# A change to a kernel

A Trainium2 kernel in raw Bass. Each change is traced through the code before it is run; then its result is given, and at the end why.

## The inputs

From the reference program:

~~~python
kernel_name = 'mk_decoder_preln_d1_seqx_r8_22faf7'
~~~

The reference program's inputs, by name, type and shape:

~~~text
x: float32 [32, 64, 256]
ctx_2048: float32 [32, 64, 256]
mask_BxSx4224_bf0: bool [32, 64, 528]
L0_attn_W_xy: float32 [512, 256]
L0_attn_ig_w: float32 [16, 16, 16]
L0_attn_ig_b: float32 [16, 16]
L0_attn_ag_w: float32 [16, 16, 16]
L0_attn_ag_b: float32 [16, 16]
L0_attn_a_param: float32 [256]
L0_attn_conv_w: float32 [4, 256]
L0_attn_conv_b: float32 [256]
L0_attn_W_resid: float32 [256, 256]
L0_xattn_wq: float32 [256, 256]
L0_xattn_wk: float32 [256, 256]
L0_xattn_wv: float32 [256, 256]
L0_xattn_wo: float32 [256, 256]
L0_ffn_Wg: float32 [8, 256, 256]
L0_ffn_Wu: float32 [8, 256, 256]
L0_ffn_Wd: float32 [8, 256, 256]
L0_ffn_Wr: float32 [256, 8]
L0_ffn_temperature: float32 [1]
~~~

## The kernel

This version passes the check below. Parts that the changes do not touch are left out, as marked.

~~~python
from contextlib import ExitStack
import concourse.bass as bass
from concourse import mybir
ALU = mybir.AluOpType
ACT = mybir.ActivationFunctionType
AX = mybir.AxisListType
F32 = mybir.dt.float32
F32R = mybir.dt.float32r
P = 128
SEQ = 64
D = 256
C = D // P
BLK = 512
TPB = BLK // P
# ... lines 15 to 23 left out
class Tally:
    def __init__(self, sem, per_block, base=0):
        self.sem, self.per_block, self.base = sem, per_block, base
    def start(self, eng):
        eng.sem_inc(self.sem, self.base)
    def at(self, b, k):
# ... lines 30 to 36 stand in the diff
    E = w_experts.shape[0]
    WE = w_experts.shape[2]
    STEPS = NB
    PAIR = 2 * STEPS
# ... lines 41 to 46 stand in the diff
            return stack.enter_context(nc.sbuf_tensor(name, shape, dt))
        def sem(name):
            return stack.enter_context(nc.semaphore(name))
        def tally(name, per_block):
            return Tally(sem(name), per_block)
        def loop_tally(name, per_step):
            return Tally(sem(name), per_step, base=1)
        x_all = sb("x_all", [P, NT, D])
        x3t_hi = sb("x3t_hi", [P, C, tokens], F32R)
# ... lines 56 to 58 left out
        w_raw = sb("w_raw", [P, WE])
        w_hi = sb("w_hi", [P, 2, WE], F32R)
        w_lo = sb("w_lo", [P, 2, WE], F32R)
        w_xy_hi = sb("w_xy_hi", [P, C, 2 * D], F32R)
        w_xy_lo = sb("w_xy_lo", [P, C, 2 * D], F32R)
        w1 = sb("w1", [P, 2 * C * P + C * D])
        w_gates = w1[:, 0:2 * C * P].rearrange("p (g c n) -> p g c n", g=2, c=C)
        w_resid = w1[:, 2 * C * P:].rearrange("p (k n) -> p k n", k=C)
        w2 = sb("w2", [P, C * D + C * E])
        w_v = w2[:, 0:C * D].rearrange("p (k n) -> p k n", k=C)
        w_r = w2[:, C * D:].rearrange("p (k n) -> p k n", k=C)
# ... lines 70 to 77 stand in the diff
        sp = sb("sp", [P, 5, C])
        temp = sb("temp", [P, 1])
        inv_temp = sb("inv_temp", [P, 1])
        exponent = sb("exponent", [P, TPB])
        earlier = sb("earlier", [P, E, E])
# ... lines 83 to 88 left out
        h_lo = sb("h_lo", [P, 2, C, BLK], F32R)
        x1t_hi, x1t_lo, x2t_hi, x2t_lo = h_hi[:, 0], h_lo[:, 0], h_hi[:, 1], h_lo[:, 1]
        xr_pad = sb("xr_pad", [P, C, SPB, PADDED])
        gelu_y = sb("gelu_y", [P, C, BLK])
        xc = sb("xc", [P, C, BLK])
        sig = sb("sig", [P, 2, C, BLK])
        gated = sb("gated", [P, C, BLK])
        a = sb("a", [P, C, BLK])
        tnh = sb("tnh", [P, C, BLK])
# ... lines 98 to 114 stand in the diff
        gsum, none_in, fsum = (sb(n, [P, TPB]) for n in ("gsum", "none_in", "fsum"))
        above, equal = (probs_t[:, n, :, :].rearrange("p m q -> p (m q)").rearrange("p (t i j) -> p t i j", t=TPB, i=E)
# ... lines 117 to 119 left out
        banks = [stack.enter_context(nc.psum_tensor(f"bank{n}", [P, BLK], F32)) for n in range(8)]
        pT = banks[0:2]
        pA = banks[2:4]
        pB = banks[4:6]
        pS = banks[6:8]
        s_x0 = sem("x_block0_in")
        s_xrest = sem("x_rest_in")
        s_w1 = sem("w1_in")
# ... lines 128 to 141 stand in the diff
        s_landed = sem("raw_weights_in")
        pool_passed = sem("pool_waits_passed")
# ... lines 144 to 150 left out
        tp_taken = tally("probs_t_taken", 2)
# ... lines 152 to 161 left out
        multsq_done = tally("multsq_done", C)
        sqrt_done = tally("sqrt_done", C)
# ... lines 164 to 177 stand in the diff
        exp_done = tally("exp_done", 2)
        sum_done = tally("sum_done", 2)
        pv_done = tally("pv_done", 2)
        x2_done = tally("x2_done", TPB)
        router_done = tally("router_done", 1)
        logits_done = tally("logits_done", 1)
        route_step = tally("route_step", 25)
        route_act = tally("route_act", 3)
        split3 = tally("x3_split", 2 * C)
        gu_done = loop_tally("gate_up_done", C)
        silu_done = loop_tally("silu_done", C)
        hraw_done = loop_tally("h_done", C)
# ... lines 190 to 194 left out
        wlo_done = loop_tally("w_lo_done", 1)
        QKO, EXPERT0 = 0, 1
# ... lines 197 to 204 left out
        block = stack.enter_context(nc.Block())
        @block.sync
# ... lines 207 to 225 stand in the diff
                    .then_inc(s_landed, 16)
            for b in range(NB):
                sp_eng.wait_ge(acc_done.sem, acc_done.at((E - 1) * STEPS + b, TPB))
                sp_eng.dma_start(out_tiles[:, TPB * b:TPB * b + TPB, :],
                                 x_all[:, TPB * b:TPB * b + TPB, :]).then_inc(s_out, 16)
            sp_eng.wait_ge(s_out, 16 * NB)
        @block.gpsimd
        def _(pool):
# ... lines 234 to 240 left out
            def split_landed(landing, n, hi, lo):
                pool.wait_ge(s_landed, landing * 16 + 16)
                pool.sem_inc(pool_passed, 1)
                pool.tensor_copy(hi, w_raw[:, 0:n]).then_inc(whi_done.sem, 1)
                pool.wait_ge(whi_done.sem, whi_done.at(landing, 1))
                pool.tensor_tensor(lo, w_raw[:, 0:n], hi.bitcast(F32), ALU.subtract).then_inc(wlo_done.sem, 1)
# ... lines 247 to 251 left out
            def input_gate(b):
                for c in range(C):
                    pool.wait_ge(conv_step.sem, conv_step.at(b, CW * (c + 1)))
                    pool.wait_ge(gate_taken.sem, gate_taken.at(b, 2 * c + 1))
                    if b > 0:
# ... lines 257 to 272 stand in the diff
                    pool.wait_ge(t_hi[2].sem, t_hi[2].at(b, c + 1))
                    pool.tensor_copy(x3t_hi[:, c, cols], x3t[:, c, :]).then_inc(split3.sem, 1)
                for c in range(C):
                    pool.wait_ge(split3.sem, split3.at(b, c + 1))
                    pool.tensor_tensor(x3t_lo[:, c, cols], x3t[:, c, :], x3t_hi[:, c, cols].bitcast(F32),
                                       ALU.subtract).then_inc(split3.sem, 1)
            def split_h(n, parity):
                for f in range(C):
                    pool.wait_ge(hraw_done.sem, hraw_done.at(n, f + 1))
                    pool.wait_ge(hhi_done.sem, hhi_done.at(n, f + 1))
                    pool.tensor_tensor(h_lo[:, parity, f, :], h_raw[parity][:, f, :],
                                       h_hi[:, parity, f, :].bitcast(F32), ALU.subtract).then_inc(hlo_done.sem, 1)
# ... lines 285 to 289 left out
            pool.memset(earlier[:], 1.0).then_inc(s_const, 1)
            pool.wait_ge(s_const, 3)
# ... lines 292 to 297 stand in the diff
                    inverse_deviation(0, 1)
                if i < NB:
# ... lines 300 to 303 left out
                    split_expert(0, 0)
                if i >= 2:
# ... lines 306 to 316 stand in the diff
                    inverse_deviation(2, i - 1)
            split_h(1, 1)
# ... lines 319 to 329 left out
        def _(act):
            for t in (silu_done, hhi_done):
                t.start(act)
            act.dma_start(vec[:], channel_vecs).then_inc(s_vec, 16)
            act.dma_start(temp[:], temperature.partition_broadcast(P)).then_inc(s_vec, 16)
            act.dma_start(w1[:], w_stage1).then_inc(s_w1, 16)
            act.dma_start(w2[:], w_stage2).then_inc(s_w2, 16)
# ... lines 337 to 339 left out
            act.activation(w_xy_hi[:].rearrange("p k n -> p (k n)"), w_raw[:, 0:C * 2 * D], ACT.Copy).then_inc(s_wxy_hi, 1)
            def copy_out(b, psum, dst, ready, k, taken):
                act.wait_ge(ready.sem, ready.at(b, k + 1))
                act.activation(dst, psum, ACT.Copy).then_inc(taken.sem, 1)
# ... lines 344 to 349 stand in the diff
                    act.wait_ge(conv_step.sem, conv_step.before(b))
                for c in range(C):
                    copy_out(b, pA[c][:].rearrange("p (s t) -> p s t", s=SPB), xr_pad[:, c, :, CW - 1:PADDED],
                             xr_done, c, xr_taken)
            def gelus(b):
                if b > 0:
                    act.wait_ge(scan_step.sem, scan_step.before(b))
# ... lines 357 to 359 left out
            def sigmoids(b, c):
                if b > 0:
                    act.wait_ge(gated_done.sem, gated_done.before(b))
# ... lines 363 to 366 left out
            def decays(b):
                act.wait_ge(s_setup, SETUP_STEPS)
                if b > 0:
                    act.wait_ge(scan_step.sem, scan_step.before(b))
# ... lines 371 to 381 left out
            def roots(b):
                for c in range(C):
# ... lines 384 to 391 stand in the diff
                    part = probs[SEQ * s:SEQ * s + SEQ, :, :, s, :]
                    act.activation(part, part, ACT.Exp, scale=SCALE).then_inc(exp_done.sem, 1)
            def take_tp(b):
                if b >= 2:
                    act.wait_ge(route_step.sem, route_step.before(b - 1))
                for n in range(2):
                    copy_out(b, pT[n][:].rearrange("p (t k q) -> p t k q", t=2, k=2),
                             probs_t[:, 2 * n:2 * n + 2, :, :], tp_done, n, tp_taken)
            def route_sigmoid(b):
                act.wait_ge(logits_done.sem, logits_done.at(b, 1))
                act.activation(inside[:], inside[:], ACT.Sigmoid).then_inc(route_act.sem, 1)
            def route_exponentials(b):
                act.wait_ge(route_step.sem, route_step.at(b, R_DIST))
                act.activation(golden[:], dist[:], ACT.Exp, scale=-10.0).then_inc(route_act.sem, 1)
                act.activation(fallback[:], dist[:], ACT.Exp, scale=-1.0 / 0.3).then_inc(route_act.sem, 1)
# ... lines 407 to 409 left out
            def round_h(n, parity):
                for f in range(C):
                    act.wait_ge(hraw_done.sem, hraw_done.at(n, f + 1))
                    act.activation(h_hi[:, parity, f, :], h_raw[parity][:, f, :], ACT.Copy).then_inc(hhi_done.sem, 1)
            take_t(0, 0, x1t_hi)
            take_xr(0)
            for i in range(NB + 1):
                if i < NB:
                    sigmoids(i, 0)
                if i >= 1:
# ... lines 420 to 429 stand in the diff
                else:
# ... lines 431 to 456 stand in the diff
                    take_xr(i + 1)
                if i >= 1:
                    exponentials(i - 1)
                if 2 <= i < NB:
                    route_exponentials(i - 2)
# ... lines 462 to 484 stand in the diff
                        silu(pair * PAIR + j, f, j % 2)
                    round_h(pair * PAIR + j, j % 2)
            for n in range((E - 2) * STEPS + LOOPED, E * STEPS):
                for f in range(C):
                    silu(n, f, n % 2)
                round_h(n, n % 2)
        @block.tensor
        def _(pe):
            for t in (gu_done, down_done):
                t.start(pe)
            def product(dst, lhs, rhs, done=None):
                for k in range(C):
                    last = pe.matmul(dst, lhs(k), rhs(k), start=(k == 0), stop=(k == C - 1))
                if done is not None:
                    last.then_inc(done.sem, 1)
            def split_product(dst, lhs_hi, lhs_lo, rhs_hi, rhs_lo, done=None):
                n = 0
                for k in range(C):
                    for p, q in ((lhs_hi, rhs_hi), (lhs_hi, rhs_lo), (lhs_lo, rhs_hi)):
                        last = pe.matmul(dst, p(k), q(k), start=(n == 0), stop=(n == 3 * C - 1))
                        n += 1
                if done is not None:
                    last.then_inc(done.sem, 1)
            def transposes(n, b):
                for c in range(C):
                    for t in range(TPB):
                        if c == 0:
                            pe.wait_ge(ln_done[n].sem, ln_done[n].at(b, t + 1))
                        last = pe.transpose(pT[c][:, P * t:P * t + P], xn[n][:, t, P * c:P * c + P], ident[:])
                    last.then_inc(t_done[n].sem, 1)
# ... lines 515 to 539 left out
            def resid(b):
                pe.wait_ge(scan_step.sem, scan_step.at(b, 4 * C))
                for t in range(TPB):
# ... lines 543 to 546 left out
                    dst = pA[t // 2][:, D * (t % 2):D * (t % 2) + D]
                    product(dst, lambda k: h[:, k, P * t:P * t + P], lambda k: w_resid[:, k, :],
                            resid_done if t % 2 else None)
            def queries(b):
                pe.wait_ge(t_lo[1].sem, t_lo[1].at(b, C))
                if b > 0:
                    pe.wait_ge(v_taken.sem, v_taken.before(b))
                for n in range(C):
                    cols = slice(P * n, P * n + P)
                    split_product(pB[n][:], lambda k: w_q_hi[:, k, cols], lambda k: w_q_lo[:, k, cols],
                                  lambda k: x2t_hi[:, k, :], lambda k: x2t_lo[:, k, :], q_done)
# ... lines 558 to 582 stand in the diff
                    pair = slice(P * t, P * t + P)
                    for m, key in enumerate((ctxt, knt)):
                        at = D * (t % 2) + P * m
                        for k in range(C):
                            last = pe.matmul(pS[t // 2][:, at:at + P], qt[:, k, pair], key[:, k, pair],
                                             start=(k == 0), stop=(k == C - 1))
                    if t % 2:
                        last.then_inc(score_done.sem, 1)
            def probs_transpose(b):
                pe.wait_ge(exp_done.sem, exp_done.at(b, 2))
                for t in range(TPB):
                    for m in range(2):
                        at = D * (t % 2) + P * m
                        last = pe.transpose(pT[t // 2][:, at:at + P],
                                            probs[:, t, m, :, :].rearrange("p s k -> p (s k)"), ident[:])
# ... lines 598 to 615 stand in the diff
            def gate_up(n, j, f):
                par, cols = (j // STEPS) % 2, slice(BLK * (j % STEPS), BLK * (j % STEPS) + BLK)
                for which in range(2):
                    def at(k):
                        start = (which * C + k) * D + P * f
                        return slice(start, start + P)
                    split_product(gu_banks(n, f)[which][:], lambda k: w_hi[:, par, at(k)], lambda k: w_lo[:, par, at(k)],
                                  lambda k: x3t_hi[:, k, cols], lambda k: x3t_lo[:, k, cols],
                                  gu_done if which else None)
            def gate_ups(n, j):
                for f in range(C):
                    pe.wait_ge(hraw_done.sem, hraw_done.at(n - 1, f + 1))
                    gate_up(n, j, f)
            def down(n, j):
                par = (j // STEPS) % 2
                pe.wait_ge(acc_done.sem, acc_done.before(n))
                pe.wait_ge(hlo_done.sem, hlo_done.at(n, C))
                for t in range(TPB):
                    def rows(f):
                        start = (2 * C + f) * D
                        return slice(start, start + D)
                    tile = slice(P * t, P * t + P)
                    split_product(down_bank(t // 2)[:, D * (t % 2):D * (t % 2) + D],
# ... lines 639 to 641 left out
            pe.wait_ge(s_ident, 2)
# ... lines 643 to 656 stand in the diff
                if i >= 1:
                    transposes(1, i - 1)
                if i < NB:
# ... lines 660 to 681 stand in the diff
                if i < NB:
                    resid(i)
# ... lines 684 to 703 stand in the diff
            transposes(2, NB - 1)
            router(NB - 1)
            gate_ups(2, 2)
            down(1, 1)
            pe.wait_ge(split3.sem, split3.at(NB - 1, 2 * C))
            gate_ups(3, 3)
            down(2, 2)
            with pe.Fori(0, E // 2 - 1) as pair:
                for j in range(LOOPED, LOOPED + PAIR):
                    if j % STEPS == 0:
                        pe.wait_ge(wlo_done.sem, wlo_done.at(pair * 2 + (EXPERT0 + j // STEPS), 1))
                    gate_ups(pair * PAIR + j, j)
                    down(pair * PAIR + (j - 1), j - 1)
            for n in range((E - 2) * STEPS + LOOPED, E * STEPS + 1):
                if n < E * STEPS:
                    if n % STEPS == 0:
                        pe.wait_ge(wlo_done.sem, wlo_done.at(EXPERT0 + n // STEPS, 1))
# ... lines 721 to 723 left out
        def _(dve):
            for t in (hraw_done, acc_done):
                t.start(dve)
            def layernorm(n, b):
                if b > 0:
                    dve.wait_ge(t_done[n].sem, t_done[n].before(b))
                if n:
                    dve.wait_ge((x1_done, x2_done)[n - 1].sem, (x1_done, x2_done)[n - 1].at(b, (2, TPB)[n - 1]))
# ... lines 732 to 739 left out
            def normalize(n, b):
                dve.wait_ge(ln_rstd[n].sem, ln_rstd[n].at(b, 1))
                for t in range(TPB):
                    dve.tensor_scalar(xn[n][:, t, :], x_all[:, TPB * b + t, :], mv[:, n, t, 0:1], rstd[:, n, t:t + 1],
                                      ALU.subtract, ALU.mult).then_inc(ln_done[n].sem, 1)
# ... lines 745 to 749 left out
            def conv(b):
                if b > 0:
                    dve.wait_ge(gate_done.sem, gate_done.before(b))
                if b > 0:
                    dve.wait_ge(gated_done.sem, gated_done.before(b))
# ... lines 755 to 772 left out
            def scan(b):
                if b > 0:
                    dve.wait_ge(resid_done.sem, resid_done.before(b))
# ... lines 776 to 794 left out
            def softmax_shift(b):
                def own(n, s):
                    return pS[n][SEQ * s:SEQ * s + SEQ, :].rearrange("p (t m s k) -> p t m s k", t=2, m=2, s=2)[:, :, :, s, :]
                for n in range(2):
                    dve.wait_ge(score_done.sem, score_done.at(b, n + 1))
# ... lines 800 to 802 left out
                for n in range(2):
                    for s in range(2):
                        dve.wait_ge(max_done.sem, max_done.at(b, 2 * n + s + 1))
                        rows = slice(SEQ * s, SEQ * s + SEQ)
                        for u in range(2):
                            t = 2 * n + u
                            ins = dve.tensor_scalar(probs[rows, t, :, s, :], own(n, s)[:, u, :, :],
                                                    smax[rows, t:t + 1], None, ALU.subtract)
                        ins.then_inc(sub_done.sem, 1)
            def softmax_sum(b):
                dve.wait_ge(exp_done.sem, exp_done.at(b, 2))
                dve.tensor_reduce(ssum[:], probs[:].rearrange("p t m s k -> p t (m s k)"), AX.X, ALU.add)\
# ... lines 815 to 820 stand in the diff
                    if t % 2 == 0:
                        dve.wait_ge(pv_done.sem, pv_done.at(b, t // 2 + 1))
                    tile = x_all[:, TPB * b + t, :]
                    dve.scalar_tensor_tensor(out=tile, in0=pS[t // 2][:, D * (t % 2):D * (t % 2) + D],
                                             scalar=sinv[:, t:t + 1], in1=tile, op0=ALU.mult, op1=ALU.add)\
                        .then_inc(x2_done.sem, 1)
            def route_logits(b):
                dve.wait_ge(router_done.sem, router_done.at(b, 1))
                dve.tensor_scalar(inside[:], pS[0][:, 0:TPB * E].rearrange("p (t e) -> p t e", t=TPB),
                                  inv_temp[:, 0:1], None, ALU.mult).then_inc(logits_done.sem, 1)
            def route_distance(b):
                dve.wait_ge(route_act.sem, route_act.at(b, 1))
                dve.tensor_scalar(zone[:], inside[:], GOLDEN_CENTER, None, ALU.subtract).then_inc(route_step.sem, 1)
                dve.wait_ge(route_step.sem, route_step.at(b, 1))
                dve.scalar_tensor_tensor(out=dist[:], in0=zone[:], scalar=-1.0, in1=zone[:], op0=ALU.mult,
                                         op1=ALU.max).then_inc(route_step.sem, 1)
                dve.wait_ge(route_step.sem, route_step.at(b, R_DIST))
                dve.tensor_scalar(zone[:], inside[:], GOLDEN_UPPER, None, ALU.is_le).then_inc(route_step.sem, 1)
                dve.wait_ge(route_step.sem, route_step.at(b, R_DIST + 1))
                dve.scalar_tensor_tensor(out=zone[:], in0=inside[:], scalar=GOLDEN_LOWER, in1=zone[:],
                                         op0=ALU.is_ge, op1=ALU.mult).then_inc(route_step.sem, 1)
            def spread(v):
                return v[:].unsqueeze(2).to_broadcast([P, TPB, E])
            def route_ranks(b):
                done = [R_DIST + 2]
                def step(ins):
                    done[0] += 1
                    ins.then_inc(route_step.sem, 1)
                    dve.wait_ge(route_step.sem, route_step.at(b, done[0]))
                fb_i = fallback[:].unsqueeze(3).to_broadcast([P, TPB, E, E])
                fb_j = fallback[:].unsqueeze(2).to_broadcast([P, TPB, E, E])
                dve.wait_ge(route_act.sem, route_act.at(b, 3))
                dve.wait_ge(route_step.sem, route_step.at(b, R_DIST + 2))
                step(dve.tensor_tensor(golden[:], golden[:], zone[:], ALU.mult))
                step(dve.tensor_reduce(gsum[:], golden[:], AX.X, ALU.add))
                step(dve.tensor_scalar(none_in[:], gsum[:], 1e-8, None, ALU.is_lt))
                step(dve.tensor_tensor(above, fb_j, fb_i, ALU.is_gt))
                step(dve.tensor_tensor(equal, fb_j, fb_i, ALU.is_equal))
                dve.wait_ge(s_const, 5)
                step(dve.tensor_tensor(equal, equal, earlier[:].unsqueeze(1).to_broadcast([P, TPB, E, E]), ALU.mult))
                step(dve.tensor_tensor(above, above, equal, ALU.add))
                step(dve.tensor_reduce(rank[:], above, AX.X, ALU.add))
                step(dve.scalar_tensor_tensor(out=fallback[:], in0=rank[:], scalar=2.0, in1=fallback[:],
                                              op0=ALU.is_lt, op1=ALU.mult))
                assert done[0] == R_RANKED
            def route_weights(b):
                done = [R_RANKED]
                def step(ins):
                    done[0] += 1
                    ins.then_inc(route_step.sem, 1)
                    dve.wait_ge(route_step.sem, route_step.at(b, done[0]))
                step(dve.tensor_reduce(fsum[:], fallback[:], AX.X, ALU.add))
                step(dve.tensor_scalar(fsum[:], fsum[:], 1e-8, None, ALU.max))
                step(dve.reciprocal(fsum[:], fsum[:]))
                step(dve.tensor_tensor(fsum[:], fsum[:], none_in[:], ALU.mult))
                step(dve.tensor_tensor(fallback[:], fallback[:], spread(fsum), ALU.mult))
                step(dve.tensor_scalar(none_in[:], none_in[:], -1.0, 1.0, ALU.mult, ALU.add))
                step(dve.tensor_tensor(golden[:], golden[:], spread(none_in), ALU.mult))
                step(dve.tensor_tensor(golden[:], golden[:], fallback[:], ALU.add))
                step(dve.tensor_reduce(gsum[:], golden[:], AX.X, ALU.add))
                step(dve.tensor_scalar(gsum[:], gsum[:], 1e-8, None, ALU.max))
                step(dve.reciprocal(gsum[:], gsum[:]))
                step(dve.tensor_tensor(combine[:, TPB * b:TPB * b + TPB, :], golden[:], spread(gsum), ALU.mult))
                assert done[0] == route_step.per_block
            def gated_up(n, f, parity):
                dve.wait_ge(silu_done.sem, silu_done.at(n, f + 1))
                dve.wait_ge(gu_done.sem, gu_done.at(n, f + 1))
                dve.tensor_tensor(h_raw[parity][:, f, :], gu_banks(n, f)[1][:], silu_g[:, parity, f, :], ALU.mult)\
                    .then_inc(hraw_done.sem, 1)
            def gated_ups(n, parity):
                dve.wait_ge(hlo_done.sem, hlo_done.before(n - 1))
                for f in range(C):
                    gated_up(n, f, parity)
            def accumulate(n, e, blk):
                dve.wait_ge(acc_done.sem, acc_done.before(n))
                for t in range(TPB):
                    if t % 2 == 0:
                        dve.wait_ge(down_done.sem, down_done.at(n, t // 2 + 1))
                    at = TPB * blk + t
                    weight = combine[:, at, e:e + 1] if isinstance(e, int) else combine[:, at, bass.ds(e, 1)]
                    dve.scalar_tensor_tensor(out=x_all[:, at, :], in0=down_bank(t // 2)[:, D * (t % 2):D * (t % 2) + D],
                                             scalar=weight, in1=x_all[:, at, :], op0=ALU.mult, op1=ALU.add)\
                        .then_inc(acc_done.sem, 1)
# ... lines 904 to 915 left out
            dve.tensor_tensor(w_xy_lo[:].rearrange("p k n -> p (k n)"), w_raw[:, 0:C * 2 * D],
                              w_xy_hi[:].rearrange("p k n -> p (k n)").bitcast(F32), ALU.subtract).then_inc(s_wxy_lo, 1)
# ... lines 918 to 936 left out
            for i in range(NB + 1):
                if i < NB - 1:
                    if i == 0:
# ... lines 940 to 950 stand in the diff
                    multiplier_squared(i)
                if 0 < i < NB - 1:
# ... lines 953 to 966 stand in the diff
                    rest_of_t(0, i + 1, x1t_hi, x1t_lo)
                if 3 <= i < NB:
                    route_ranks(i - 3)
# ... lines 970 to 975 stand in the diff
                    conv(i + 1)
# ... lines 977 to 979 left out
                else:
                    gated_up(0, 1, 0)
                if i >= 1:
                    softmax_sum(i - 1)
# ... lines 984 to 1005 stand in the diff
                    gated_ups(pair * PAIR + j, j % 2)
                    accumulate(pair * PAIR + (j - 1), pair * 2 + (j - 1) // STEPS, (j - 1) % STEPS)
            for n in range((E - 2) * STEPS + LOOPED, E * STEPS + 1):
                if n < E * STEPS:
                    gated_ups(n, n % 2)
                accumulate(n - 1, (n - 1) // STEPS, (n - 1) % STEPS)
def lay_rows(w):
    return w.reshape(2, 128, -1).transpose(1, 0, 2)
def kernel(**inputs):
# ... lines 1015 to 1018 left out
    B, S, d = v["x"].shape
    tokens = B * S
    def block_diagonal(w):
        out = np.zeros((2, 8, 16, 8, 16), w.dtype)
        for n in range(8):
            out[:, n, :, n, :] = w.reshape(2, 8, 16, 16)[:, n]
        return out.reshape(2, 128, 128).transpose(1, 0, 2)
    def flat(*parts):
        return np.ascontiguousarray(np.concatenate([p.reshape(128, -1) for p in parts], axis=1))
    def channels(a):
        return a.reshape(2, 128).T.reshape(128, 2, 1)
# ... lines 1030 to 1036 stand in the diff
    experts = np.stack([v["L0_ffn_Wg"], v["L0_ffn_Wu"], v["L0_ffn_Wd"]], axis=1)
    experts = experts.reshape(experts.shape[0], 3, 2, 128, 256).transpose(0, 3, 1, 2, 4)
# ... lines 1039 to 1044 stand in the diff
        "w_stage1": w_stage1,
        "w_stage2": w_stage2,
        "channel_vecs": vecs,
        "w_experts": np.ascontiguousarray(experts).reshape(experts.shape[0], 128, -1),
        "temperature": np.ascontiguousarray(v["L0_ffn_temperature"]),
# ... lines 1050 to 1056 left out
~~~

## The check

Each version is built for the chip and then run in the instruction-level simulator with its race detector on. The run must end, and the outputs must be finite and agree with the reference within bounds. A version can fail by a data race, a semaphore race, a deadlock, NaN or inf, wrong values, a read of memory that it has not written, or a refusal by the build. The simulator fills memory that was never written with NaN and refuses most reads of bytes that still belong to an earlier tile.

## Change 1, to the kernel above

~~~diff
--- before.py
+++ after.py
@@ -30,7 +30,7 @@
         return b * self.per_block + (k + self.base)
     def before(self, b):
         return self.at(b, 0)
-def decoder_kernel(nc, x, ctx_t, w_xy_d, w_qko_d, w_stage1, w_stage2, channel_vecs, w_experts, temperature, out):
+def decoder_kernel(nc, x, ctx, ctx_t, w_xy_d, w_qko_d, w_stage1, w_stage2, channel_vecs, w_experts, temperature, out):
     tokens = x.shape[0]
     NB = tokens // BLK
     NT = tokens // P
@@ -41,6 +41,7 @@
     EARLY = 2
     LOOPED = 4
     x_tiles = x.rearrange("(t p) d -> p t d", p=P)
+    ctx_tiles = ctx.rearrange("(t p) d -> p t d", p=P)
     out_tiles = out.rearrange("(t p) d -> p t d", p=P)
     with ExitStack() as stack:
         def sb(name, shape, dt=F32):
@@ -70,8 +71,8 @@
         (w_q_hi, w_k_hi, w_o_hi), (w_q_lo, w_k_lo, w_o_lo) = (
             [w[:, 1, C * D * n:C * D * (n + 1)].rearrange("p (k n) -> p k n", k=C) for n in range(3)]
             for w in (w_hi, w_lo))
-        w_vo_hi = sb("w_vo_hi", [P, C, D], F32R)
-        w_vo_lo = sb("w_vo_lo", [P, C, D], F32R)
+        w_v_hi = sb("w_v_hi", [P, C, D], F32R)
+        w_v_lo = sb("w_v_lo", [P, C, D], F32R)
         vec = sb("vec", [P, C, 8])
         decay = sb("decay", [P, C])
         neg_decay = sb("neg_decay", [P, C])
@@ -98,17 +99,17 @@
         mult = sb("mult", [P, C, BLK])
         h = sb("h", [P, C, BLK])
         ctxt = sb("ctxt", [P, C, BLK])
-        ctxt_hi = sb("ctxt_hi", [P, C, BLK], F32R)
-        ctxt_lo = sb("ctxt_lo", [P, C, BLK], F32R)
+        v_ctx = sb("v_ctx", [P, TPB, D])
         qt = sb("qt", [P, C, BLK])
         knt = sb("knt", [P, C, BLK])
-        v_ctx = sb("v_ctx", [P, TPB, D])
         v_new = sb("v_new", [P, TPB, D])
         smax = sb("smax", [P, TPB])
         ssum = sb("ssum", [P, TPB])
         sinv = sb("sinv", [P, TPB])
         probs = sb("probs", [P, TPB, 2, 2, SEQ])
         probs_t = sb("probs_t", [P, TPB, 2, P])
+        ot_hi = sb("ot_hi", [P, C, BLK], F32R)
+        ot_lo = sb("ot_lo", [P, C, BLK], F32R)
         x3t = sb("x3t", [P, C, BLK])
         inside, dist, zone, golden, fallback, rank = (sb(n, [P, TPB, E]) for n in (
             "inside", "dist", "zone", "golden", "fallback", "rank"))
@@ -128,14 +129,14 @@
         s_w2 = sem("w2_in")
         s_vec = sem("vec_in")
         s_out = sem("out_written")
-        s_ctx = sem("ctx_in")
+        s_ctxt = sem("ctx_t_in")
+        s_ctx = sem("ctx_rows_in")
         s_ident = sem("ident_ready")
         s_const = sem("const_ready")
         s_sp_act = sem("softplus_act")
         s_setup = sem("dve_setup")
-        s_wvo = sem("wvo_ready")
-        s_wvo_hi = sem("wvo_hi")
-        s_wvo_lo = sem("wvo_lo")
+        s_wv_hi = sem("w_v_hi_ready")
+        s_wv_lo = sem("w_v_lo_ready")
         s_wxy_in = sem("raw_w_xy_in")
         s_wxy_hi = sem("w_xy_hi")
         s_wxy_lo = sem("w_xy_lo")
@@ -164,14 +165,15 @@
         scan_step = tally("scan_step", 4 * C)
         resid_done = tally("resid_done", 2)
         x1_done = tally("x1_done", 2)
-        ctx_hi = tally("ctx_hi", C)
-        ctx_lo = tally("ctx_lo", C)
+        o_done = tally("o_done", C)
+        o_hi = tally("o_hi", C)
+        o_lo = tally("o_lo", C)
         q_done = tally("q_done", C)
         q_taken = tally("q_taken", C)
         k_done = tally("k_done", C)
         k_taken = tally("k_taken", C)
-        v_done = tally("v_done", 4)
-        v_taken = tally("v_taken", 4)
+        v_done = tally("v_done", 2)
+        v_taken = tally("v_taken", 2)
         score_done = tally("score_done", 2)
         max_done = tally("max_done", 4)
         sub_done = tally("sub_done", 4)
@@ -207,19 +209,18 @@
         def _(sp_eng):
             sp_eng.dma_start(x_all[:, 0:TPB, :], x_tiles[:, 0:TPB, :]).then_inc(s_x0, 16)
             sp_eng.dma_start(w_raw[:, 0:C * 2 * D], w_xy_d).then_inc(s_wxy_in, 16)
-            sp_eng.dma_start(ctxt[:], ctx_t[0]).then_inc(s_ctx, 16)
             sp_eng.dma_start(x_all[:, TPB:, :], x_tiles[:, TPB:, :]).then_inc(s_xrest, 16)
             sp_eng.wait_ge(s_wxy_lo, 1)
             sp_eng.dma_start(w_raw[:], w_qko_d).then_inc(s_landed, 16)
+            sp_eng.dma_start(ctxt[:], ctx_t[0]).then_inc(s_ctxt, 16)
+            sp_eng.dma_start(v_ctx[:], ctx_tiles[:, 0:TPB, :]).then_inc(s_ctx, 16)
             sp_eng.wait_ge(wlo_done.sem, wlo_done.before(EXPERT0))
-            sp_eng.wait_ge(s_wvo, C)
             sp_eng.dma_start(w_raw[:], w_experts[0]).then_inc(s_landed, 16)
             for b in range(1, NB):
-                if b > 0:
-                    sp_eng.wait_ge(ctx_lo.sem, ctx_lo.before(b))
-                if b > 0:
-                    sp_eng.wait_ge(score_done.sem, score_done.before(b))
-                sp_eng.dma_start(ctxt[:], ctx_t[b]).then_inc(s_ctx, 16)
+                sp_eng.wait_ge(score_done.sem, score_done.before(b))
+                sp_eng.dma_start(ctxt[:], ctx_t[b]).then_inc(s_ctxt, 16)
+                sp_eng.wait_ge(o_done.sem, o_done.before(b))
+                sp_eng.dma_start(v_ctx[:], ctx_tiles[:, TPB * b:TPB * b + TPB, :]).then_inc(s_ctx, 16)
             with sp_eng.Fori(1, E) as e:
                 sp_eng.wait_ge(wlo_done.sem, wlo_done.before(EXPERT0 + e))
                 sp_eng.dma_start(w_raw[:], w_experts[bass.ds(e, 1)].rearrange("o p n -> (o p) n"))\
@@ -257,16 +258,6 @@
                         pool.wait_ge(scan_step.sem, scan_step.before(b))
                     pool.tensor_tensor(gated[:, c, :], xc[:, c, :], sig[:, 0, c, :], ALU.mult)\
                         .then_inc(gated_done.sem, 1)
-            def split_ctx(b):
-                pool.wait_ge(s_ctx, 16 * b + 16)
-                if b > 0:
-                    pool.wait_ge(v_done.sem, v_done.at(b - 1, 2))
-                for c in range(C):
-                    pool.tensor_copy(ctxt_hi[:, c, :], ctxt[:, c, :]).then_inc(ctx_hi.sem, 1)
-                for c in range(C):
-                    pool.wait_ge(ctx_hi.sem, ctx_hi.at(b, c + 1))
-                    pool.tensor_tensor(ctxt_lo[:, c, :], ctxt[:, c, :], ctxt_hi[:, c, :].bitcast(F32),
-                                       ALU.subtract).then_inc(ctx_lo.sem, 1)
             def split_x3(b):
                 cols = slice(BLK * b, BLK * b + BLK)
                 for c in range(C):
@@ -292,6 +283,10 @@
             pool.affine_select(out=earlier[:], in_=earlier[:], compare_op=ALU.is_gt, fill=0.0, base=0,
                                pattern=[[1, E], [-1, E]], channel_multiplier=0).then_inc(s_const, 1)
             pool.memset(probs[:], 0.0).then_inc(s_const, 1)
+            pool.wait_ge(s_w2, 16)
+            pool.tensor_copy(w_v_hi[:], w_v[:]).then_inc(s_wv_hi, 1)
+            pool.wait_ge(s_wv_hi, 1)
+            pool.tensor_tensor(w_v_lo[:], w_v[:], w_v_hi[:].bitcast(F32), ALU.subtract).then_inc(s_wv_lo, 1)
             split_landed(QKO, WE, w_hi[:, 1, :], w_lo[:, 1, :])
             for i in range(NB + 1):
                 if i == 0:
@@ -306,11 +301,10 @@
                     split_x3(i - 2)
                 if i < NB:
                     inverse_deviation(1, i)
-                    split_ctx(i)
                 if i == NB:
                     pool.wait_ge(q_done.sem, q_done.at(NB - 1, C))
                     pool.wait_ge(k_done.sem, k_done.at(NB - 1, C))
-                    pool.wait_ge(v_done.sem, v_done.at(NB - 1, 2))
+                    pool.wait_ge(pv_done.sem, pv_done.at(NB - 1, 2))
                     split_expert(1, 1)
                     split_h(0, 0)
                 if i >= 1:
@@ -344,6 +338,10 @@
             def take_t(n, b, dst):
                 for c in range(C):
                     copy_out(b, pT[c][:], dst[:, c, :], t_done[n], c, t_hi[n])
+            def take_x3t(b):
+                if b > 0:
+                    act.wait_ge(split3.sem, split3.before(b))
+                take_t(2, b, x3t)
             def take_xr(b):
                 act.wait_ge(s_const, 2)
                 if b > 0:
@@ -384,8 +382,10 @@
                     act.wait_ge(multsq_done.sem, multsq_done.at(b, c + 1))
                     act.activation(mult[:, c, :], tnh[:, c, :], ACT.Sqrt).then_inc(sqrt_done.sem, 1)
             def take_v(b, n):
-                copy_out(b, pB[n % 2][:].rearrange("p (t d) -> p t d", t=2),
-                         (v_ctx, v_new)[n // 2][:, 2 * (n % 2):2 * (n % 2) + 2, :], v_done, n, v_taken)
+                copy_out(b, pB[n][:].rearrange("p (t d) -> p t d", t=2), v_new[:, 2 * n:2 * n + 2, :], v_done, n, v_taken)
+            def take_o(b):
+                for c in range(C):
+                    copy_out(b, pS[c][:], ot_hi[:, c, :], o_done, c, o_hi)
             def exponentials(b):
                 for s in range(2):
                     act.wait_ge(sub_done.sem, sub_done.at(b, 4))
@@ -420,10 +420,6 @@
                     take_t(1, i - 1, x2t_hi)
                 if i < NB:
                     sigmoids(i, 1)
-                if i == 0:
-                    for k in range(C):
-                        act.wait_ge(s_wvo, k + 1)
-                        act.activation(w_vo_hi[:, k, :], pS[k][:, 0:D], ACT.Copy).then_inc(s_wvo_hi, 1)
                 if i < NB:
                     decays(i)
                     tanhs(i)
@@ -431,26 +427,23 @@
                     silu(0, 0, 0)
                 if i == 0:
                     take_t(0, 1, x1t_hi)
-                if i >= 2:
-                    if i > 2:
-                        act.wait_ge(split3.sem, split3.before(i - 2))
-                    take_t(2, i - 2, x3t)
+                if 2 <= i < NB:
+                    take_x3t(i - 2)
                 if i < NB:
                     roots(i)
                     gelus(i)
                 if i >= 1:
                     for n in range(C):
                         copy_out(i - 1, pB[n][:], qt[:, n, :], q_done, n, q_taken)
-                if i == NB:
-                    route_sigmoid(NB - 2)
-                    route_exponentials(NB - 2)
                 if 0 < i < NB - 1:
                     take_t(0, i + 1, x1t_hi)
                 if i >= 1:
                     for n in range(C):
                         copy_out(i - 1, pS[n][:], knt[:, n, :], k_done, n, k_taken)
+                if i == NB:
+                    take_x3t(NB - 2)
+                if i >= 1:
                     take_v(i - 1, 0)
-                    take_v(i - 1, 1)
                 if 2 <= i < NB:
                     route_sigmoid(i - 2)
                 if i < NB - 1:
@@ -462,23 +455,26 @@
                 if i == NB:
                     silu(0, 1, 0)
                 if i >= 1:
-                    take_v(i - 1, 2)
                     take_tp(i - 1)
-                    take_v(i - 1, 3)
-            round_h(0, 0)
+                    take_v(i - 1, 1)
+                if i == NB:
+                    round_h(0, 0)
+                if i >= 1:
+                    take_o(i - 1)
             silu(1, 0, 1)
             silu(1, 1, 1)
+            route_sigmoid(NB - 2)
             round_h(1, 1)
-            act.wait_ge(split3.sem, split3.before(NB - 1))
-            take_t(2, NB - 1, x3t)
+            take_x3t(NB - 1)
+            route_exponentials(NB - 2)
             silu(2, 0, 0)
             silu(2, 1, 0)
             round_h(2, 0)
-            route_sigmoid(NB - 1)
-            route_exponentials(NB - 1)
             silu(3, 0, 1)
             silu(3, 1, 1)
+            route_sigmoid(NB - 1)
             round_h(3, 1)
+            route_exponentials(NB - 1)
             with act.Fori(0, E // 2 - 1) as pair:
                 for j in range(LOOPED, LOOPED + PAIR):
                     for f in range(C):
@@ -558,25 +554,19 @@
             def keys(b):
                 if b > 0:
                     pe.wait_ge(x2_done.sem, x2_done.before(b))
-                    pe.wait_ge(logits_done.sem, logits_done.before(b))
+                    pe.wait_ge(logits_done.sem, logits_done.before(min(b, NB - 2)))
                 for n in range(C):
                     cols = slice(P * n, P * n + P)
                     split_product(pS[n][:], lambda k: w_k_hi[:, k, cols], lambda k: w_k_lo[:, k, cols],
                                   lambda k: x2t_hi[:, k, :], lambda k: x2t_lo[:, k, :], k_done)
             def values(b, n):
-                if n < 2:
-                    pe.wait_ge(ctx_lo.sem, ctx_lo.at(b, C))
-                    pe.wait_ge(q_taken.sem, q_taken.at(b, n + 1))
-                    hi, lo, w, wl = ctxt_hi, ctxt_lo, w_o_hi, w_o_lo
-                else:
-                    pe.wait_ge(v_taken.sem, v_taken.at(b, n - 1))
-                    hi, lo, w, wl = x2t_hi, x2t_lo, w_vo_hi, w_vo_lo
+                pe.wait_ge(q_taken.sem, q_taken.at(b, n + 1))
                 for u in range(2):
-                    t = 2 * (n % 2) + u
-                    tile = slice(P * t, P * t + P)
-                    split_product(pB[n % 2][:, D * u:D * u + D], lambda k: hi[:, k, tile], lambda k: lo[:, k, tile],
-                                  lambda k: w[:, k, :], lambda k: wl[:, k, :], v_done if u else None)
+                    tile = slice(P * (2 * n + u), P * (2 * n + u) + P)
+                    split_product(pB[n][:, D * u:D * u + D], lambda k: x2t_hi[:, k, tile], lambda k: x2t_lo[:, k, tile],
+                                  lambda k: w_v_hi[:, k, :], lambda k: w_v_lo[:, k, :], v_done if u else None)
             def scores(b):
+                pe.wait_ge(s_ctxt, 16 * b + 16)
                 pe.wait_ge(q_taken.sem, q_taken.at(b, C))
                 pe.wait_ge(k_taken.sem, k_taken.at(b, C))
                 for t in range(TPB):
@@ -598,18 +588,32 @@
                     if t % 2:
                         last.then_inc(tp_done.sem, 1)
             def attend(b):
+                pe.wait_ge(s_ctx, 16 * b + 16)
                 pe.wait_ge(sub_done.sem, sub_done.at(b, 4))
-                pe.wait_ge(v_taken.sem, v_taken.at(b, 4))
+                pe.wait_ge(v_taken.sem, v_taken.at(b, 2))
+                if b == NB - 1:
+                    pe.wait_ge(logits_done.sem, logits_done.at(NB - 2, 1))
+                for c in range(C):
+                    for t in range(TPB):
+                        if c == 0:
+                            pe.wait_ge(tp_taken.sem, tp_taken.at(b, t // 2 + 1))
+                        for m, v in enumerate((v_ctx, v_new)):
+                            last = pe.matmul(pS[c][:, P * t:P * t + P], v[:, t, P * c:P * c + P], probs_t[:, t, m, :],
+                                             start=(m == 0), stop=(m == 1))
+                    last.then_inc(o_done.sem, 1)
+            def project(b):
+                pe.wait_ge(o_lo.sem, o_lo.at(b, C))
                 for t in range(TPB):
-                    pe.wait_ge(tp_taken.sem, tp_taken.at(b, t // 2 + 1))
-                    dst = pS[t // 2][:, D * (t % 2):D * (t % 2) + D]
-                    for m, v in enumerate((v_ctx, v_new)):
-                        last = pe.matmul(dst, probs_t[:, t, m, :], v[:, t, :], start=(m == 0), stop=(m == 1))
-                    if t % 2:
-                        last.then_inc(pv_done.sem, 1)
+                    tile = slice(P * t, P * t + P)
+                    split_product(pS[t // 2][:, D * (t % 2):D * (t % 2) + D], lambda k: ot_hi[:, k, tile],
+                                  lambda k: ot_lo[:, k, tile], lambda k: w_o_hi[:, k, :], lambda k: w_o_lo[:, k, :],
+                                  pv_done if t % 2 else None)
             def router(b):
                 pe.wait_ge(t_hi[2].sem, t_hi[2].at(b, C))
-                pe.wait_ge(x2_done.sem, x2_done.at(b, TPB))
+                if b == NB - 2:
+                    pe.wait_ge(sub_done.sem, sub_done.at(NB - 1, 4))
+                else:
+                    pe.wait_ge(x2_done.sem, x2_done.at(b, TPB))
                 for t in range(TPB):
                     product(pS[0][:, E * t:E * t + E], lambda k: x3t[:, k, P * t:P * t + P], lambda k: w_r[:, k, :],
                             router_done if t == TPB - 1 else None)
@@ -643,14 +647,6 @@
             transposes(0, 0)
             pe.wait_ge(s_wxy_lo, 1)
             xr(0)
-            pe.wait_ge(s_w2, 16)
-            pe.wait_ge(s_landed, 16)
-            for k in range(C):
-                for j in range(C):
-                    last = pe.matmul(pS[k][:, 0:D], w_v[:, j, P * k:P * k + P],
-                                     w_raw[:, (2 * C + j) * D:(2 * C + j + 1) * D],
-                                     start=(j == 0), stop=(j == C - 1))
-                last.then_inc(s_wvo, 1)
             pe.wait_ge(s_w1, 16)
             gates(0, 0)
             for i in range(NB + 1):
@@ -660,22 +656,24 @@
                     gates(i, 1)
                 if i < NB:
                     y(i)
-                if i >= 2:
+                if 2 <= i < NB:
                     pe.wait_ge(t_lo[1].sem, t_lo[1].at(i - 1, C))
                     transposes(2, i - 2)
-                if i >= 1:
-                    if i == 1:
-                        pe.wait_ge(wlo_done.sem, wlo_done.at(QKO, 1))
-                        pe.wait_ge(s_wvo_lo, C)
+                if i == 1:
+                    pe.wait_ge(wlo_done.sem, wlo_done.at(QKO, 1))
+                    pe.wait_ge(s_wv_lo, 1)
+                if i >= 1:
                     queries(i - 1)
-                if i >= 2:
+                if 2 <= i < NB:
                     router(i - 2)
                 if i < NB - 1:
                     transposes(0, i + 1)
                 if i >= 1:
                     keys(i - 1)
+                if i == NB:
+                    transposes(2, NB - 2)
+                if i >= 1:
                     values(i - 1, 0)
-                    values(i - 1, 1)
                     scores(i - 1)
                 if i < NB - 1:
                     xr(i + 1)
@@ -684,20 +682,22 @@
                 else:
                     pe.wait_ge(hraw_done.sem, hraw_done.at(0, 1))
                     gate_up(0, 0, 1)
-                if i >= 1:
-                    values(i - 1, 2)
+                    router(NB - 2)
+                if i >= 1:
                     probs_transpose(i - 1)
-                    values(i - 1, 3)
+                    values(i - 1, 1)
+                    attend(i - 1)
                 if i < NB - 1:
                     gates(i + 1, 0)
                 elif i == NB - 1:
                     pe.wait_ge(wlo_done.sem, wlo_done.at(EXPERT0, 1))
                     pe.wait_ge(x1_done.sem, x1_done.at(NB - 1, 2))
                     gate_up(0, 0, 0)
-                if i >= 1:
-                    attend(i - 1)
-            pe.wait_ge(hraw_done.sem, hraw_done.at(0, C))
-            gate_up(1, 1, 0)
+                else:
+                    pe.wait_ge(hraw_done.sem, hraw_done.at(0, C))
+                    gate_up(1, 1, 0)
+                if i >= 1:
+                    project(i - 1)
             down(0, 0)
             pe.wait_ge(hraw_done.sem, hraw_done.at(1, 1))
             gate_up(1, 1, 1)
@@ -815,6 +815,11 @@
                     .then_inc(sum_done.sem, 1)
                 dve.wait_ge(sum_done.sem, sum_done.at(b, 1))
                 dve.reciprocal(sinv[:], ssum[:]).then_inc(sum_done.sem, 1)
+            def rest_of_o(b):
+                for c in range(C):
+                    dve.wait_ge(o_hi.sem, o_hi.at(b, c + 1))
+                    dve.tensor_tensor(ot_lo[:, c, :], pS[c][:], ot_hi[:, c, :].bitcast(F32), ALU.subtract)\
+                        .then_inc(o_lo.sem, 1)
             def x2(b):
                 dve.wait_ge(sum_done.sem, sum_done.at(b, 2))
                 for t in range(TPB):
@@ -940,11 +945,6 @@
                         dve.wait_ge(s_xrest, 16)
                     layernorm(0, i + 1)
                 if i == 0:
-                    for k in range(C):
-                        dve.wait_ge(s_wvo_hi, k + 1)
-                        dve.tensor_tensor(w_vo_lo[:, k, :], pS[k][:, 0:D], w_vo_hi[:, k, :].bitcast(F32),
-                                          ALU.subtract).then_inc(s_wvo_lo, 1)
-                if i == 0:
                     normalize(0, i + 1)
                     rest_of_t(0, i + 1, x1t_hi, x1t_lo)
                 if i < NB:
@@ -953,14 +953,11 @@
                     normalize(0, i + 1)
                 if i == NB:
                     gated_up(0, 0, 0)
-                if i >= 2:
+                if 2 <= i < NB:
                     route_logits(i - 2)
                 if i == NB:
                     route_ranks(NB - 3)
                     route_weights(NB - 3)
-                    route_distance(NB - 2)
-                    route_ranks(NB - 2)
-                    route_weights(NB - 2)
                 if i < NB:
                     scan(i)
                 if 0 < i < NB - 1:
@@ -970,6 +967,8 @@
                     route_weights(i - 3)
                 if i >= 1:
                     softmax_shift(i - 1)
+                if i == NB:
+                    route_logits(NB - 2)
                 if 2 <= i < NB:
                     route_distance(i - 2)
                 if i < NB - 1:
@@ -984,22 +983,28 @@
                 if i < NB:
                     normalize(1, i)
                 if i >= 1:
+                    rest_of_o(i - 1)
+                if i == NB:
+                    gated_up(1, 0, 1)
+                if i >= 1:
                     x2(i - 1)
                     layernorm(2, i - 1)
                 if i < NB:
                     rest_of_t(1, i, x2t_hi, x2t_lo)
                 if i >= 1:
                     normalize(2, i - 1)
-            gated_up(1, 0, 1)
             accumulate(0, 0, 0)
             gated_up(1, 1, 1)
-            route_logits(NB - 1)
+            route_distance(NB - 2)
+            route_ranks(NB - 2)
             gated_ups(2, 0)
             accumulate(1, 0, 1)
+            route_weights(NB - 2)
+            route_logits(NB - 1)
+            gated_ups(3, 1)
+            accumulate(2, 0, 2)
             route_distance(NB - 1)
             route_ranks(NB - 1)
-            gated_ups(3, 1)
-            accumulate(2, 0, 2)
             route_weights(NB - 1)
             with dve.Fori(0, E // 2 - 1) as pair:
                 for j in range(LOOPED, LOOPED + PAIR):
@@ -1030,7 +1035,7 @@
     w_stage1 = flat(block_diagonal(v["L0_attn_ig_w"]),
                     block_diagonal(v["L0_attn_ag_w"]), lay_rows(v["L0_attn_W_resid"].T))
     w_qko = flat(*(lay_rows(v[n].T) for n in ("L0_xattn_wq", "L0_xattn_wk", "L0_xattn_wo")))
-    w_stage2 = flat(lay_rows(v["L0_xattn_wv"]), lay_rows(v["L0_ffn_Wr"]))
+    w_stage2 = flat(lay_rows(v["L0_xattn_wv"].T), lay_rows(v["L0_ffn_Wr"]))
     vecs = np.ascontiguousarray(np.concatenate(
         [channels(v["L0_attn_conv_w"][i]) for i in range(4)]
         + [channels(v[n]) for n in ("L0_attn_conv_b", "L0_attn_ig_b", "L0_attn_ag_b", "L0_attn_a_param")], axis=2))
@@ -1039,6 +1044,7 @@
     ctx_t = v["ctx_2048"].reshape(tokens // BLK, BLK, 2, 128).transpose(0, 3, 2, 1)
     arrays = {
         "x": np.ascontiguousarray(v["x"].reshape(tokens, d)),
+        "ctx": np.ascontiguousarray(v["ctx_2048"].reshape(tokens, d)),
         "ctx_t": np.ascontiguousarray(ctx_t),
         "w_xy": flat(lay_rows(v["L0_attn_W_xy"].T)),
         "w_qko": w_qko,
~~~

### Trace

1. The diff, in order.
- Signature and `ctx_tiles`: new input `ctx`, viewed `(t p) d`.
- `w_vo_hi/lo` become `w_v_hi/lo`; `ctxt_hi/lo` become `ot_hi/lo`; `v_ctx` moves in the list.
- Semaphores: `s_ctxt`, `s_ctx`, `s_wv_hi/lo`; tallies `o_done`, `o_hi`, `o_lo`; `v_done` and `v_taken` go from 4 to 2.
- SP: `ctxt` and `v_ctx` loads; the `s_wvo` wait is gone.
- Pool: `split_ctx` removed, `w_v` split added, `pv_done` wait before `split_expert(1, 1)`.
- ACT: `take_x3t`, `take_v` to `v_new` only, `take_o`, tail reordered.
- PE: `values` on x2 only, transposed `attend`, `project`, and router and transposes of NB-2 moved.
- DVE: `rest_of_o`, `gated_up(1, 0, 1)` earlier, routing of NB-2 later.
- Host: `w_stage2` takes `wv.T`; `"ctx"` added.

2. Space. Both renamed pairs keep their shapes, and `v_ctx` only moves. Net growth is zero.

3. Arithmetic. The old fused weight was `w_v[:, j, P*k..]` transposed times `wo.T`, which is `wv.T @ wo.T`. The new value is `x2 @ wv.T`, with the rows of `wv.T` on partitions: K is the input and N the output. In `attend`, the lhsT `v[:, t, P*c:..]` is [key, channel] and the rhs `probs_t[:, t, m, :]` is [key, query], so `pS[c]` holds [channel, query]. `project` takes `ot[:, k, tile]` as [channel, token] against `w_o[:, k, :]`. Normalization by `sinv` stays in `x2`. A `v_ctx` tile has 128 token rows, matching the 128 keys of `ctxt` columns. The algebra agrees.

4. Accumulation in `attend`. Each 128-column group opens with m=0 and closes with m=1 before the next. The Trainium skill's PSUM page says `first_mm` clears bits over the bank, not data. No two groups are open together, so finished columns survive.

5. SP loads. For b=1, `ctxt` waits score_done 2 (scores 0 complete) and `v_ctx` waits o_done 2 (attend 0 complete). Readers wait `s_ctxt` and `s_ctx` at 16b+16. For b=NB-1 the pattern is the same. Each semaphore has one load in flight, and each load follows its reader's previous wait. The reload of `w_raw` with expert 0 waits `wlo_done.before(1)` = 2 (start 1, landing 0 one). PE no longer reads `w_raw`, so the removed `s_wvo` wait guarded nothing that remains.

6. `w_v` split. Pool waits `s_w2` 16, copies, waits `s_wv_hi` 1 and subtracts. PE waits `s_wv_lo` 1 at i=1. Does the router's read of `w_r` lose its own `s_w2` wait? Router 0 runs at i=2, behind that `s_wv_lo` wait, which follows Pool's `s_w2` wait. It is covered.

7. `pS` within a block. Keys are taken (`k_taken`), scores read by DVE (`sub_done` 4), then attend writes. ACT reads `pS[c]` after `o_done`; DVE reads the same bank only after `o_hi`. `project` waits `o_lo.at(b, C)`, so neither reader is left. `x2` reads `pS[0]` after pv_done 1 while PE fills `pS[1]`: different banks.

8. `pS[0]` and the routers. For i<NB, router(i-2) waits `x2_done.at(b, TPB)` and keys(i-1) waits logits of i-2. At i=NB, keys(NB-1) waits `logits_done.before(NB-2)`, meaning logits NB-3, the last router issued. Router(NB-2) then waits `sub_done.at(NB-1, 4)`, so the scores have been read; `attend(NB-1)` waits `logits_done.at(NB-2, 1)`. Router(NB-1) waits x2 of NB-1. All are fenced.

9. `ot_hi`, `ot_lo`, `v_new`. Take_o(b) needs `o_done` of b, issued on PE after project(b-1). The Trainium skill's TensorE page says MATMULs complete in program order, so the old reads are finished. `rest_of_o` is behind `o_hi`. `v_new` is rewritten after `v_done` of b, later on PE than attend(b-1).

10. `pT` at i=NB. transposes(2, NB-2) follows queries, which wait `t_lo[1].at(NB-1, C)`, so both readers of the x2 transpose are finished. Before probs_transpose, router(NB-2) waits `t_hi[2].at(NB-2, C)`. transposes(2, NB-1) comes after attend's `tp_taken` waits.

11. `pB`. values(b, n) waits `q_taken` n+1; queries of b+1 wait v_taken 2(b+1); attend waits `v_taken.at(b, 2)`. The bodies of `gu_banks`, `down_bank`, `y` and `gates` are left out, so their banks cannot be checked directly. The printed wait of attend leaves `pB` drained before down(0, 0), as it did with count 4.

12. x3t. Take_x3t(NB-2) overwrites it: Pool's reads are behind `split3.before`, and router(NB-3) precedes the transposes on PE. gate_up(1, 1, 0) reads x3 block 1 (NB=4 fits the printed constants). Router(NB-2)'s wait on `t_hi[2]` of block 2 implies `split3.before(2)`, hence block 1 split. Router(NB-1) likewise covers block 2 for gate_ups(2, 2).

13. Weights slot 1. `w_o` is now read in project(NB-1). Pool waits `pv_done.at(NB-1, 2)` before `split_expert(1, 1)`, which covers it. q and k have their own waits and `w_v_*` is separate.

14. Does that Pool wait close a cycle at i=NB? project needs `o_lo`, from DVE rest_of_o, from take_o. PE's preceding gate_up(1, 1, 0) needs hraw of (0, C): DVE gated_up(0, 1, 0), fed by silu(0, 1, 0), fed by gate_up(0, 0, 1). ACT's round_h(0, 0) needs the same hraw only. None needs Pool's later work. DVE gated_up(1, 0, 1) needs gate_up(1, 1, 0), before project, and silu(1, 0, 1), after take_o; both are reachable. Normalize(2, NB-1) needs inverse_deviation(2), after split_h(0, 0), whose h_hi precedes take_o. No cycle.

15. Tail. route_distance(NB-2) needs route_sigmoid, after silu(1, 1, 1); that needs gate_up(1, 1, 1), whose hraw(1, 1) is already made. Route_ranks(NB-2) needs the exponentials, after round_h(1, 1) and take_x3t(NB-1); DVE did gated_up(1, 1, 1) first, and PE transposes follow gate_up(1, 1, 1). route_logits(NB-1) precedes gated_ups(3, 1), while ACT's silu(3) precedes route_sigmoid(NB-1) and needs only PE; round_h(3, 1) comes after. Progress continues.

16. Routing buffers. `above` and `equal` lie in `probs_t`; route_ranks(NB-2) follows x2(NB-1), which follows attend. take_tp(NB-1) waits route_step of NB-3 complete. accumulate(2, 0, 2) uses block 2 after route_weights(NB-2); block 3 is weighted before the loop. `inside` is rewritten only after route_weights(NB-2).

17. h aliases. round_h(1, 1) writes `x2t_hi`; its hraw(1, ·) comes from gate_up(1, 1, ·), issued after values(NB-1, 1). The operands of `rest_of_o` are one PSUM and one SBUF, a legal VectorE pair. The aliases of `h_raw` are left out.

18. Weighing: no printed line gives a fault. The riskiest new access is attend(NB-1) overwriting `pS[0]` after router(NB-2) used it, closed by `pe.wait_ge(logits_done.sem, logits_done.at(NB-2, 1))`. The next is the late `w_o` read, closed by Pool's `pv_done` wait. The forecast is a pass, with residual doubt on the unseen bank maps.

Verdict before the run: it passes the check (chance of passing: 85 in 100).

### Result

The version passed the check.

## Why change 1 passed

A near version failed with a data race:

~~~text
PsumBankConflict: PSUM bank conflict (core 0): DVE READ(bank6) and the earlier PE WRITE(bank6) both use PSUM bank 6, partitions 0-31, and nothing orders them: the earlier instruction is PE instruction #294 and engine DVE is only synchronized with PE instructions through #280.
Prior Instruction I-1353 :  PE Matmult out=[dt.float32@bank6_set:[[512, 128], [1, 512]]] in=[dt.float32r@h_hi_set+1536:[[2048, 128], [1, 512]], dt.float32r@w_lo_set+2304:[[3072, 128], [1, 128]]] start_tensor_calc=False stop_tensor_calc=True tile_size=(128, 128) tile_position=(0, 0)  update:S[k_done]++1
[cut]
~~~

From that version to this one:

~~~diff
--- before.py
+++ after.py
@@ -555,6 +555,5 @@
                 if b > 0:
                     pe.wait_ge(x2_done.sem, x2_done.before(b))
-                    if b > 1:
-                        pe.wait_ge(logits_done.sem, logits_done.before(b - 1))
+                    pe.wait_ge(logits_done.sem, logits_done.before(min(b, NB - 2)))
                 for n in range(C):
                     cols = slice(P * n, P * n + P)
~~~

The tightest place is `keys(b)` writing `pS[0]`, which is bank 6 (`pS = banks[6:8]`), just after `router(b - 1)` left its logits there for DVE's `route_logits`.

`logits_done` adds 1 per block, so `before(b)` needs b increments, covering blocks 0 to b-1. `logits_done.before(min(b, NB - 2))` therefore waits for the last router issued: block b-1 while b < NB-1. For b = NB-1 it stops at NB-3, because `router(NB - 2)` now runs after these keys. A plain `before(NB - 1)` there would wait for logits not yet produced (not run).

The near version waited only under `if b > 1`, for `before(b - 1)`. At b=1 nothing covered the logits of block 0, and at b=2 only block 0 was covered. At b = NB-1 = 3 both forms need 2.

Its message shows a PE write to bank 6 updating `k_done`, hence the last matmul of `keys` with n=0, unordered with a DVE read. That read is likely `route_logits`; the message does not name it.

The rule, that two engines must not use one bank and quadrant unordered, is in the message. The Trainium skill's page "PSUM — Partial Sum Buffer" likewise reports a hardware collision error.

The trace in hindsight. The forecast was right. Step 8 decided it: it ties keys(i-1) to "logits of i-2" and keys(NB-1) to "logits NB-3, the last router issued". Recounted, those are i-1 and NB-2 increments, both correct, and the first is what the near version lacked.

Step 18 ranked `attend` over `pS[0]` as riskiest; its closing line holds, though the near failure was in `keys`, already closed in step 8.

Step 11 rests partly on the left-out `gu_banks` and `down_bank`, and step 17 leaves the `h_raw` aliases open. Step 12 takes NB=4 from printed constants. The pass settles these doubts for the simulator only; a chip was not run.

To carry over. When a PSUM producer is moved past another writer of its bank, recount the later writer's wait for the first, middle and last block: unless another wait already covers it, the wait must cover the last producer actually issued before it, not one block less, and it must not ask for one not yet issued.
